# A change to a kernel

A Trainium2 kernel in raw Bass. Each change is traced through the code before it is run; then its result is given, and at the end why.

## The inputs

From the reference program:

~~~python
kernel_name = 'mk_adj_ffn_d2_adj_r2_33fd1d'
~~~

The reference program's inputs, by name, type and shape:

~~~text
x: float32 [128, 64, 128]
adj: float32 [128, 64, 64]
L0_gnn_weight: float32 [128, 128]
L0_gnn_bias: float32 [128]
L0_ffn_ln1_w: float32 [128]
L0_ffn_ln2_w: float32 [128]
L0_ffn_wq: float32 [128, 128]
L0_ffn_wk: float32 [64, 128]
L0_ffn_wv: float32 [64, 128]
L0_ffn_wo: float32 [128, 128]
L0_ffn_router_w: float32 [8, 128]
L0_ffn_w1: float32 [8, 341, 128]
L0_ffn_w2: float32 [8, 128, 341]
L0_ffn_w3: float32 [8, 341, 128]
L1_gnn_weight: float32 [128, 128]
L1_gnn_bias: float32 [128]
L1_ffn_router_w1: float32 [128, 64]
L1_ffn_router_b1: float32 [64]
L1_ffn_router_w2: float32 [64, 6]
L1_ffn_router_b2: float32 [6]
L1_ffn_expert_w1: float32 [6, 128, 128]
L1_ffn_expert_b1: float32 [6, 128]
L1_ffn_expert_w2: float32 [6, 128, 128]
L1_ffn_expert_b2: float32 [6, 128]
L1_ffn_expert_w3: float32 [6, 128, 128]
L1_ffn_expert_b3: float32 [6, 128]
~~~

## The kernel

This version passes the check below. Parts that the changes do not touch are left out, as marked.

~~~python
from contextlib import ExitStack
import numpy as np
import concourse.bass as bass
from concourse import mybir
P = 128
NB, NN, C = 128, 64, 128
TOK = NB * NN
TG = 4
GT = TG * P
NG = TOK // GT
GR = GT // NN
NH, HD = 4, 32
# ... lines 13 to 15 left out
NE1, RH = 6, 64
# ... lines 17 to 22 left out
C_ID, C_COS, C_SIN, C_MASK = 0, 128, 192, 256
# ... lines 24 to 27 left out
def constants():
# ... lines 29 to 34 left out
    c[:, C_COS:C_COS + NN] = np.tile(np.cos(emb).T, (NH, 1))
    c[:, C_SIN:C_SIN + NN] = np.tile((np.sin(emb) * sign).T, (NH, 1))
# ... lines 37 to 48 left out
        self.sem, self.names = sem, names.split()
    def at(self, name, g):
        return g * len(self.names) + (self.names.index(name) + 1)
# ... lines 52 to 55 left out
def exists(g):
    return not isinstance(g, int) or 0 <= g < NG
def build(nc, x, adj_t, gnn0_w, gnn0_b, ln1, ln2, wqkv, wo, router0, w13, w2, gnn1_w, gnn1_b,
# ... lines 59 to 62 left out
    V, S, T, G = nc.vector, nc.scalar, nc.tensor, nc.gpsimd
# ... lines 64 to 67 left out
    def first(g):
        return isinstance(g, int) and g == 0
    with ExitStack() as whole:
# ... lines 71 to 74 left out
        sb, sem = sb_in(whole), sem_in(whole)
        banks = [whole.enter_context(nc.psum_tensor(f"bank{i}", [P, 512], f32)) for i in range(8)]
# ... lines 77 to 93 left out
        with ExitStack() as ctx:
            sb, sem = sb_in(ctx), sem_in(ctx)
            f_all = sb("f_all", [P, NG * TG, C])
            gw, gb, wo_sb = sb("gw", [P, C]), sb("gb", [P, C]), sb("wo_sb", [P, C])
# ... lines 98 to 103 left out
            xn, adjt, tT, hp = (sb(n, [P, TG, C]) for n in ("xn", "adjt", "tT", "hp"))
# ... lines 105 to 119 left out
            lg, top, topi = sb("lg", [P, TG, 8]), sb("top", [P, TG, 8]), sb("topi", [P, TG, 8], u32)
# ... lines 121 to 129 left out
            ld_x, ld_adj, ld_w, ld_big, ld_w2 = (sem(n) for n in ("ld_x", "ld_adj", "ld_w", "ld_big", "ld_w2"))
            zeroed = sem("zeroed")
            dve_w, pool_w = sem("dve_w"), sem("pool_w")
            dve_t, pe_t = sem("dve_t"), sem("pe_t")
            B_DEG, B_GNNT, B_GNN, B_HT, B_V = 7, 1, 4, 5, 5
            B_PQ, B_PQS, B_PK, B_PKS = 3, 7, 2, 1
            B_PRT, B_Y = (2, 3), (0, 1)
            B_YT, B_WO, B_F2T, B_LOGITS, B_RANK = 3, 2, 2, 1, 0
# ... lines 138 to 143 left out
            router = Steps(sem("router"), "lg top dtop topi topf carb oh sel rk ohr slotf ssum slot keep car")
# ... lines 145 to 175 left out
            def pair(g, p):
                return (g // 2 + 1) * 16 if isinstance(g, int) else (g - p) * 8 + 16
            def stream(g, t):
                return base_all[:, bass.ds(g * TG + t, 1), :].rearrange("p o c -> p (o c)")
            with nc.Block() as block:
# ... lines 181 to 269 left out
                                pool.wait_ge(router.sem, router.at("lg", g - 1))
# ... lines 271 to 298 left out
                def _(act):
# ... lines 300 to 349 left out
                    def exp(g):
                        if g is not None:
# ... lines 352 to 354 left out
                            for t in range(TG):
                                for h in range(NH):
                                    last = S.activation(pr[:, t, h, :], sc[:, t, h, :], ACT.Exp, scale=SCALE,
                                                        bias=nmx[:, t * NH + h:t * NH + h + 1])
# ... lines 359 to 417 left out
                def _(dve):
# ... lines 419 to 473 left out
                    def x1_(g):
                        if g is not None:
                            dve.wait_ge(at["gnn"], g + 1)
                            V.tensor_tensor(base_all[:, bass.ds(g * TG, TG), :], banks[B_GNN][:, :].rearrange("p (t c) -> p t c", t=TG),
                                            base_all[:, bass.ds(g * TG, TG), :], ALU.add).then_inc(at["x1"], 1)
# ... lines 479 to 511 left out
                    def rope(g, dst, bank, col, projected, done, used):
                        if g is not None:
# ... lines 514 to 516 left out
                            V.tensor_tensor(dst[:, :].rearrange("p (g t) -> p g t", g=GR),
                                            banks[bank][:, :].rearrange("p (g t) -> p g t", g=GR),
                                            cst[:, col:col + NN].unsqueeze(1).broadcast_to([P, GR, NN]), ALU.mult).then_inc(done, 1)
# ... lines 520 to 564 left out
                    def f2_(g):
                        if g is not None:
# ... lines 567 to 571 left out
                            V.tensor_tensor(f2[:, :, :], banks[B_WO][:, :].rearrange("p (t c) -> p t c", t=TG),
                                            f_all[:, bass.ds(g * TG, TG), :], ALU.add).then_inc(at["f2"], 1)
                    def base(g):
                        if g is not None:
                            dve.wait_ge(at["f2"], g + 1)
                            V.tensor_tensor(base_all[:, bass.ds(g * TG, TG), :], f2[:, :, :], base_all[:, bass.ds(g * TG, TG), :], ALU.add).then_inc(at["base"], 1)
# ... lines 578 to 583 left out
                    def lg_(g):
                        if g is not None:
                            dve.wait_ge(at["rms"], g + 1)
                            dve.wait_ge(at["logits"], g + 1)
                            V.tensor_tensor(lg[:, :, :], banks[B_LOGITS][:, 0:TG * NN].rearrange("p (t e) -> p t e", t=TG)[:, :, 0:8],
                                            rr2[:, :].unsqueeze(2).broadcast_to([P, TG, 8]), ALU.mult).then_inc(router.sem, 1)
                    def top_(g):
                        if g is not None:
                            dve.wait_ge(router.sem, router.at("lg", g))
# ... lines 593 to 607 left out
                    def oh_(g):
                        if g is not None:
                            dve.wait_ge(router.sem, router.at("topf", g))
                            V.tensor_tensor(oh[:, :, :, :], topf[:, :, :].unsqueeze(3).broadcast_to([P, TG, 2, 8]),
                                            iota8.unsqueeze(1).unsqueeze(1).broadcast_to([P, TG, 2, 8]), ALU.is_equal).then_inc(router.sem, 1)
# ... lines 613 to 635 left out
                    def dtop_(g):
                        if g is not None:
# ... lines 638 to 640 left out
                            V.tensor_tensor(dtop[:, :, :], top[:, :, :], top[:, :, 0:1].broadcast_to([P, TG, 8]), ALU.subtract).then_inc(router.sem, 1)
# ... lines 642 to 654 left out
                    def gate(g):
                        if g is not None:
                            dve.wait_ge(at["rec"], g + 1)
                            V.tensor_tensor(gates_all[:, bass.ds(g, 1), :].rearrange("p o (t k) -> p (o t) k", k=2), etop[:, :, 0:2],
                                            rec[:, :].unsqueeze(2).broadcast_to([P, TG, 2]), ALU.mult).then_inc(at["gate"], 1)
                    def rk(g):
                        if g is not None:
                            dve.wait_ge(at["rank"], g + 1)
                            V.tensor_tensor(rank[:, :, :], banks[B_RANK][:, 0:TG * 8].rearrange("p (t e) -> p t e", t=TG),
                                            cst[:, C_BASE:C_BASE + 8].unsqueeze(1).broadcast_to([P, TG, 8]), ALU.add).then_inc(router.sem, 1)
                    def ohr_(g):
                        if g is not None:
                            dve.wait_ge(router.sem, router.at("rk", g))
                            V.tensor_tensor(ohr[:, :, :, :], oh[:, :, :, :], rank[:, :, :].unsqueeze(2).broadcast_to([P, TG, 2, 8]), ALU.mult).then_inc(router.sem, 1)
# ... lines 669 to 672 left out
                    def slot(g, p):
                        if g is not None:
                            dve.wait_ge(router.sem, router.at("slotf", g))
                            if has(g - 2):
                                dve.wait_ge(scattered[p], pair(g, p) * (2 * TG) - 16 * 2 * TG)
                            V.tensor_copy(slot_now0[p][:, :], slotf[:, :]).then_inc(router.sem, 1)
                            V.tensor_copy(slots_f[:, bass.ds(g, 1), :].rearrange("p o s -> p (o s)"), slotf[:, :]).then_inc(router.sem, 1)
# ... lines 680 to 745 left out
                def _(pe):
                    def deg_(g):
                        if g is not None:
                            if first(g):
                                pe.wait_ge(ld_w, 16 * 8)
                            pe.wait_ge(ld_adj, g * 32 + 32)
# ... lines 752 to 756 left out
                    def gnnT(g):
                        if g is not None:
                            pe.wait_ge(ld_adj, g * 32 + 32)
                            pe.wait_ge(at["xn"], g + 1)
# ... lines 761 to 768 left out
                    def gnn(g):
                        if g is not None:
# ... lines 771 to 773 left out
                            pe.wait_ge(at["tT"], g + 1)
# ... lines 775 to 894 left out
                    def logits(g):
                        if g is not None:
                            pe.wait_ge(at["f2Tc"], g + 1)
                            if exists(g + 2):
                                pe.wait_ge(at["tT"], g + 3)
# ... lines 900 to 921 left out
                    def warm7(g):
                        if exists(g - 1):
                            pe.wait_ge(router.sem, router.at("lg", g - 1))
                        elif exists(g + 1):
                            pe.wait_ge(at["tT"], g + 2)
# ... lines 927 to 995 left out
        with ExitStack() as ctx:
# ... lines 997 to 1000 left out
            prodT = sb("prodT", [P, 2, KC * P])
            ld = [sem(f"ld_slots{u}") for u in range(4)]
            st = [sem(f"st_slots{j}") for j in range(2)]
            padded, real = sem("padded"), sem("real_slots")
            pt = [sem(n) for n in ("pe_xT", "pe_h", "pe_prodT", "pe_y")]
            xT_done, h_done, prodT_done, y_done = pt
# ... lines 1007 to 1020 stand in the diff
            deg = [sb(f"deg{i}", [P, TG]) for i in range(2)]
            f3_hi = [sb(f"f3_hi{i}", [P, GT], f32r) for i in range(2)]
            f3_lo = [sb(f"f3_lo{i}", [P, GT], f32r) for i in range(2)]
            gateT = [sb(f"gateT{i}", [40, GT]) for i in range(2)]
            gateS = [sb(f"gateS{i}", [24, GT], f32r) for i in range(2)]
            gate_bc = [sb(f"gate_bc{i}", [P, NE1, GT]) for i in range(2)]
            ew1 = gate_bc[0][:, :, :].rearrange("p n t -> p (n t)")[:, 0:NE1 * C]
            x2a, x2, xn, xb, tT, f3, ob = (sb(n, [P, TG, C]) for n in ("x2a", "x2", "xn_c", "xb_c", "tT_c", "f3", "ob"))
            xscale = sb("xscale", [P, TG])
            upto = x2[:, :, :].rearrange("p t c -> p (t c)").rearrange("p (j e) -> p j e", e=8)
            work = x2a[:, :, :].rearrange("p t c -> p (t c)")
            below, reached, longer8 = work[:, 0:MB], work[:, MB:3 * MB].rearrange("p (n j) -> p n j", n=2), work[:, 192:320].rearrange("p (n a b) -> p n a b", n=2, a=8)
            passed, longer, order8, hit, hit_no = (work[:, 320 + n * 16:336 + n * 16].rearrange("p (n e) -> p n e", n=2) for n in range(5))
# ... lines 1034 to 1044 stand in the diff
            rk, ohr, gate = sb("rk", [P, TG, 2]), sb("ohr_c", [P, TG, 2, 8]), sb("gate", [P, TG, C])
            h1 = [sb(f"h1_{i}", [P, GT]) for i in range(3)]
            h2 = [f[:, :, :].rearrange("p t c -> p (t c)") for f in flat] + [act1[:, :, :].rearrange("p u c -> p (u c)")[:, 0:GT]]
            h2g = [w[:, :, :].rearrange("p u c -> p (u c)")[:, 0:GT] for w in (xs, ys, prod)]
            oT = prodT[:, :, :].rearrange("p u c -> p (u c)")[:, 0:GT]
            spare, spare2 = sb("spare_c", [P, 1]), sb("spare_d", [P, 8])
            ld_w, ld_adj = sem("ld_w1"), [sem(f"ld_adj_c{i}") for i in range(2)]
            zeroed, prepared = sem("zeroed1"), sem("prepared")
# ... lines 1053 to 1060 stand in the diff
            FIRST_M, LAST_M = 0, "m5"
            DEEP = 6
            EVEN = DEEP + DEEP % 2
            at = signals(sem, "pick held add0 add1 st0 mv0 var0 rstd0 scale xn xb aT tT gnn x3 "
                              "st1 mv1 var1 rstd1 f3 f3T hi lo rh rhr logits "
                              "etop ep gateT gTc eb oTc oT ob")
            per = {n[0].rstrip("012345"): Steps(sem("per_" + n[0]), " ".join(n)) for n in (
# ... lines 1068 to 1070 left out
                ("rb0", "rb1", "rb2", "rb4", "rb3", "rb5"),
                ("m0", "m1", "m2", "m3", "m4", "m5"),
                ("c0", "c1", "c2", "c3", "c4", "c5"))}
            router = Steps(sem("router"), "lg top dtop z zr pk dp topi e1 topf rk0 oh rk1 ohr gate ghi glo")
            def reused(engine, by, n, g):
                if n >= 3:
                    engine.wait_ge(per[by].sem, per[by].at(f"{by}{n - 3}", g))
                elif has(g - 1):
                    engine.wait_ge(per[by].sem, per[by].at(f"{by}{n + 3}", g - 1))
            def quarter(k, u):
                return (k // 4 + 1) * 16 if isinstance(k, int) else (k - u) * 4 + 16
# ... lines 1082 to 1089 left out
            def filled(g):
                return min(8 * TG * (g + 1), NBLK) if isinstance(g, int) else NBLK
            def later(g, n):
                return None if isinstance(g, int) and g < n else g
            def live(k, back):
                return not isinstance(k, int) or 0 <= k - back < NBLK
# ... lines 1096 to 1110 left out
            def pair(g, p):
                return (g // 2 + 1) * 16 if isinstance(g, int) else (g - p) * 8 + 16
            def stream(g, t):
                return base_all[:, bass.ds(g * TG + t, 1), :].rearrange("p o c -> p (o c)")
            with nc.Block() as block:
                @block.sync
                def _(sp):
                    row_reg = nc.alloc_register(mybir.EngineType.SP, "row")
                    def row_of(k):
                        sp.reg_load(row_reg, table[0:1, 1, bass.ds(k, 1)])
                        return sp.snap(row_reg, min_val=0, max_val=ROWS - P)
                    def block_of(k, u):
                        if live(k, 0):
                            if isinstance(k, int) and k == 0:
                                sp.wait_ge(scattered[0], 16 * TG * NG)
                            if isinstance(k, int) and k < NE0:
                                value = sp.value_load(due[0:1, k:k + 1], min_val=16 * 2 * TG * (NG // 2 - 1), max_val=16 * TG * NG)
                                row = k * REG * P
                            else:
                                if isinstance(k, int) and k == NE0:
# ... lines 1131 to 1137 left out
                            if isinstance(k, int) and k < NE0:
                                sp.wait_ge(scattered[1], value)
                            sp.dma_start(xs[:, u, :], slots_in[bass.ds(row, P), :]).then_inc(ld[u], 16)
                        if live(k, 8) and u % 2 == 1:
                            sp.wait_ge(y_copied, k - 7)
                            sp.dma_start(slots_out[bass.ds((k - 9) * P, 2 * P), :].rearrange("(t p) c -> p t c", p=P),
# ... lines 1144 to 1156 stand in the diff
                            sp.dma_start(gates_dram[p], gateT[p][32:32 + NE1, :]).then_inc(gates_stored, 16)
                    def gld(g, p):
                        if g is not None:
                            if has(g - 2):
                                sp.wait_ge(per["m"].sem, per["m"].at(LAST_M, g - 2))
                            sp.wait_ge(gates_stored, g * 16 + 16)
                            sp.dma_start(gate_bc[p][:, :, :], gates_dram[p].partition_broadcast(P)).then_inc(gates_loaded[p], 16)
                    def store(g):
                        if g is not None:
                            sp.wait_ge(at["ob"], g + 1)
                            sp.dma_start(out[bass.ds(g * GT, GT), :].rearrange("(t p) c -> p t c", p=P), ob[:, :, :]).then_inc(stored, 16)
# ... lines 1168 to 1172 left out
                    def zero_rows(e):
                        row = sp.value_load(fill[0:1, e:e + 1], min_val=0, max_val=ROWS - P)
                        sp.dma_start(slots_in[bass.ds(row, P), :], zrow[:, :]).then_inc(zero_fill, 16)
                    def block_and_adj(k, u):
                        block_of(k, u)
                        if isinstance(k, int) and k in (3, 5):
                            zero_rows(k - 3)
                            zero_rows(k - 2)
                        if isinstance(k, int) and LOOPED < k <= LOOPED + 2:
# ... lines 1182 to 1184 left out
                    sp.wait_ge(stored, 16 * NG)
                @block.gpsimd
                def _(pool):
                    def last_group():
                        G.memset(prod[:, :, HIDP:KC * P], 0.0).then_inc(padded, 1)
                        for n in range(2 * TG):
# ... lines 1191 to 1208 stand in the diff
                        G.tensor_tensor(deg_all[:, :], deg_all[:, :], mhalf[:, :], ALU.pow).then_inc(prepared, 1)
                        pool.wait_ge(ld_w, 16 * NW)
                        for high, w in ((ew1_hi, ew1), (rw1_hi, rw1), (eb3_hi, eb3)):
                            G.tensor_copy(high[:, :], w[:, :]).then_inc(prepared, 1)
                        pool.wait_ge(prepared, 4)
                        for low, w, high in ((ew1_lo, ew1, ew1_hi), (rw1_lo, rw1, rw1_hi), (eb3_s, eb3, eb3_hi)):
                            G.tensor_tensor(low[:, :], w[:, :], high[:, :].bitcast(f32), ALU.subtract).then_inc(prepared, 1)
                        pool.wait_ge(prepared, 7)
                        G.tensor_copy(eb3_s[0:16, :], eb3_hi[0:16, :].bitcast(f32)).then_inc(prepared, 1)
                        pool.wait_ge(prepared, 8)
                    def gt(n, g, p):
                        if g is not None:
                            if n == 0:
                                if isinstance(g, int) and g < 5:
# ... lines 1223 to 1229 left out
                                G.tensor_tensor(spare[:, :], mhalf[:, 0:1], mhalf[:, 0:1], ALU.add).then_inc(at["held"], 1)
                            if isinstance(g, int) and g < 2:
                                pool.wait_ge(y_copied, 40 + 2 * n if g == 0 else 72 + 2 * n if n < 4 else LOOPED + 1 + n)
                            G.indirect_dma_start(out=rows[p][:, n, :], out_offset=None, in_=slots_out[0:filled(g) * P, :],
                                                 in_offset=bass.IndirectOffsetOnAxis(ap=slot_now[p][:, n:n + 1], axis=0),
                                                 bounds_check=filled(g) * P - 1).then_inc(gathered[p], 16)
                    def xb_(g):
                        if g is not None:
# ... lines 1238 to 1240 left out
                            G.tensor_tensor(xb[:, :, :], x2[:, :, :], gb[:, :].unsqueeze(1).broadcast_to([P, TG, C]), ALU.add).then_inc(at["xb"], 1)
                    def rstd0(g):
                        if g is not None:
# ... lines 1244 to 1246 left out
                            G.tensor_tensor(rs_a[:, :], var_a[:, :], mhalf[:, 0:TG], ALU.pow).then_inc(at["rstd0"], 1)
                    def rstd1(g):
                        if g is not None:
# ... lines 1250 to 1252 left out
                            G.tensor_tensor(rs_b[:, :], var_b[:, :], mhalf[:, 0:TG], ALU.pow).then_inc(at["rstd1"], 1)
# ... lines 1254 to 1271 left out
                def _(act):
                    S.preload_act_table(ACT.Silu)
                    for e in range(NE0 // 2, NE0):
                        row = act.value_load(fill[0:1, e:e + 1], min_val=0, max_val=ROWS - P)
                        act.dma_start(slots_in[bass.ds(row, P), :], zrow[:, :]).then_inc(zero_fill2, 16)
                    def block_of(k, u):
                        if live(k, 2):
# ... lines 1279 to 1281 left out
                            S.activation(act1[:, u % 2, :], banks[1 + u % 2][:, 0:HIDP], ACT.Silu).then_inc(silu_done, 1)
                        if live(k, 3):
# ... lines 1284 to 1286 left out
                            S.activation(prodT[:, (u - 3) % 2, :], banks[5 + (u - 3) % 2][:, 0:KC * P], ACT.Copy).then_inc(prodT_copied, 1)
                        if live(k, 0):
# ... lines 1289 to 1291 left out
                            S.activation(xT_hi[:, u % 2, :], banks[0][:, 0:P], ACT.Copy).then_inc(hi_done, 1)
                    def ra(n, g):
                        if g is not None:
                            act.wait_ge(per["a"].sem, per["a"].at(f"a{n}", g))
                            reused(act, "b", n, g)
                            S.activation(h1[n % 3][:, :], banks[B_A[n]][:, :], ACT.Relu, bias=eb1[:, n:n + 1]).then_inc(per["ra"].sem, 1)
                    def rb(n, g):
                        if g is not None:
                            act.wait_ge(per["b"].sem, per["b"].at(f"b{n}", g))
                            reused(act, "m", n, g)
                            S.activation(h2[n % 3][:, :], banks[B_B[n]][:, :], ACT.Relu, bias=eb2[:, n:n + 1]).then_inc(per["rb"].sem, 1)
                    def tT_(g):
                        if g is not None:
# ... lines 1305 to 1311 stand in the diff
                            if has(g - 2):
                                act.wait_ge(per["a"].sem, per["a"].at("a5", g - 2))
                            S.activation(f3_hi[p][:, :], banks[B_F3T][:, :], ACT.Copy).then_inc(at["hi"], 1)
                    def rhr(g):
                        if g is not None:
# ... lines 1317 to 1323 stand in the diff
                            if has(g - 1):
                                act.wait_ge(router.sem, router.at("pk", g - 1))
                            S.activation(etop[:, :, :], dtop[:, :, :], ACT.Exp).then_inc(at["etop"], 1)
                    def ep_(g):
                        if g is not None:
                            act.wait_ge(router.sem, router.at("dp", g))
                            if has(g - 1):
                                act.wait_ge(router.sem, router.at("rk1", g - 1))
                            S.activation(ep[:, :], dp[:, :], ACT.Exp).then_inc(at["ep"], 1)
                    def gTc(g, p):
                        if g is not None:
                            act.wait_ge(at["gateT"], g + 1)
                            if has(g - 2):
                                act.wait_ge(gates_loaded[p], pair(g, p) - 16)
                                act.wait_ge(at["eb"], g - 1)
                            S.activation(gateT[p][32:40, :], banks[B_GATET][32:40, :], ACT.Copy)
                            S.activation(gateS[p][:, :], banks[B_GATET][0:24, :], ACT.Copy).then_inc(at["gTc"], 1)
                    def oTc(g):
                        if g is not None:
# ... lines 1343 to 1345 left out
                            S.activation(oT[:, :], banks[B_C][:, :], ACT.Copy).then_inc(at["oTc"], 1)
                    def body(g, p):
                        tT_(later(g[0], 1))
                        ra(0, g[1])
                        rb(5, g[2])
                        gTc(g[1], p[1])
                        ra(1, g[1])
                        rb(0, g[1])
                        ra(3, g[1])
                        oTc(g[2])
                        rb(1, g[1])
# ... lines 1357 to 1372 left out
                def _(dve):
# ... lines 1374 to 1412 left out
                    def x3_tile(t):
                        if t == 0:
                            dve.wait_ge(at["xb"], 1)
                        if t < TG - 1:
                            dve.wait_ge(tile_gnn, t + 1)
# ... lines 1418 to 1422 left out
                    def block_of(k, u):
                        if live(k, 1):
# ... lines 1425 to 1427 left out
                            if isinstance(k, int) and 0 <= k - AHEAD - 1 < TG:
                                t = k - AHEAD - 1
                                if t < TG - 1:
                                    dve.wait_ge(tile_aT, t + 1)
                                else:
                                    dve.wait_ge(at["aT"], 1)
                                V.tensor_copy(tT[:, t, :], banks[0][:, P:2 * P]).then_inc(tile_tT if t < TG - 1 else at["tT"], 1)
# ... lines 1435 to 1456 left out
                    def real_slots(step):
                        if step == 0:
                            V.tensor_tensor(lt, slots.unsqueeze(2).broadcast_to([P, NS, 8]),
                                            cst[:, C_BASE + 1:C_BASE + 9].unsqueeze(1).broadcast_to([P, NS, 8]), ALU.is_ge).then_inc(real, 1)
# ... lines 1461 to 1472 left out
                        elif step == 4:
                            dve.wait_ge(real, 7)
                            V.tensor_tensor(least, lt, at_row.unsqueeze(2).broadcast_to([P, NS, 8]), ALU.add).then_inc(real, 1)
                        elif step == 5:
                            dve.wait_ge(real, 8)
                            V.tensor_tensor(least, least, nblk[:, :].unsqueeze(1).broadcast_to([P, NS, 8]), ALU.min).then_inc(real, 1)
# ... lines 1479 to 1486 left out
                    def pick(g, p):
                        if g is not None:
                            if has(g - 2):
                                dve.wait_ge(gathered[p], pair(g, p) * (2 * TG) - 16 * 2 * TG)
                            V.tensor_copy(slot_now[p][:, :], slots_all[:, bass.ds(g, 1), :].rearrange("p o s -> p (o s)"))
                            V.tensor_copy(gate_now[p][:, :], gates_all[:, bass.ds(g, 1), :].rearrange("p o s -> p (o s)")).then_inc(at["pick"], 1)
                    def add0(g, p):
                        if g is not None:
                            dve.wait_ge(gathered[p], pair(g, p) * (2 * TG))
# ... lines 1496 to 1526 left out
                    def scale(g, p):
                        if g is not None:
                            dve.wait_ge(at["rstd0"], g + 1)
                            V.tensor_copy(deg[p][:, :], deg_all[:, bass.ds(g * TG, TG)])
                            V.tensor_tensor(xscale[:, :], rs_a[:, :], deg_all[:, bass.ds(g * TG, TG)], ALU.mult).then_inc(at["scale"], 1)
                    def xn_(g):
                        if g is not None:
                            dve.wait_ge(at["scale"], g + 1)
                            if has(g - 1):
                                dve.wait_ge(at["aT"], g)
                            for t in range(TG):
                                last = V.tensor_scalar(xn[:, t, :], x2[:, t, :], mv_a[:, t, 0:1], xscale[:, t:t + 1], ALU.subtract, ALU.mult)
                            last.then_inc(at["xn"], 1)
# ... lines 1540 to 1574 left out
                    def lo(g, p):
                        if g is not None:
                            dve.wait_ge(at["hi"], g + 1)
                            if has(g - 2):
                                dve.wait_ge(per["a"].sem, per["a"].at("a5", g - 2))
                            V.tensor_tensor(f3_lo[p][:, :], banks[B_F3T][:, :], f3_hi[p][:, :].bitcast(f32), ALU.subtract).then_inc(at["lo"], 1)
                    def m(n, g, p):
                        if g is not None:
                            dve.wait_ge(per["rb"].sem, per["rb"].at(f"rb{n}", g))
                            if n == FIRST_M:
                                dve.wait_ge(gates_loaded[p], pair(g, p))
                                if first(g):
                                    for j in range(2):
                                        dve.wait_ge(st[j], NBLK // 4 * 16)
                            reused(dve, "c", n, g)
                            V.tensor_tensor(h2g[n % 3][:, :], h2[n % 3][:, :], gate_bc[p][:, n, :], ALU.mult).then_inc(per["m"].sem, 1)
# ... lines 1591 to 1598 stand in the diff
                            held(3)
                            for t in range(TG):
                                last = V.max(top[:, t, :], lg[:, t, :])
                            last.then_inc(router.sem, 1)
                    def topi_(g):
                        if g is not None:
                            dve.wait_ge(router.sem, router.at("top", g))
                            held(4)
                            for t in range(TG):
                                last = V.max_index(topi[:, t, :], top[:, t, :], lg[:, t, :])
# ... lines 1609 to 1613 left out
                    def oh_(g):
                        if g is not None:
                            dve.wait_ge(router.sem, router.at("topf", g))
                            V.tensor_tensor(oh[:, :, :, :], topf[:, :, :].unsqueeze(3).broadcast_to([P, TG, 2, 8]),
                                            iota8.unsqueeze(1).unsqueeze(1).broadcast_to([P, TG, 2, 8]), ALU.is_equal).then_inc(router.sem, 1)
                    def dtop_(g):
                        if g is not None:
# ... lines 1621 to 1623 left out
                            V.tensor_tensor(dtop[:, :, :], top[:, :, :], top[:, :, 0:1].broadcast_to([P, TG, 8]), ALU.subtract).then_inc(router.sem, 1)
# ... lines 1625 to 1632 left out
                    def pk_(g):
                        if g is not None:
                            dve.wait_ge(router.sem, router.at("zr", g))
                            V.tensor_tensor(pk[:, :, :], etop[:, :, 0:2], zr[:, :].unsqueeze(2).broadcast_to([P, TG, 2]), ALU.mult).then_inc(router.sem, 1)
# ... lines 1637 to 1654 left out
                    def ohr_(g):
                        if g is not None:
                            dve.wait_ge(router.sem, router.at("rk1", g))
                            V.tensor_tensor(ohr[:, :, :, :], oh[:, :, :, :], rk[:, :, :].unsqueeze(3).broadcast_to([P, TG, 2, 8]), ALU.mult).then_inc(router.sem, 1)
# ... lines 1659 to 1664 left out
                    def ghi_(g):
                        if g is not None:
                            dve.wait_ge(router.sem, router.at("gate", g))
                            V.tensor_copy(gate[:, :, 0:32].bitcast(f32r).rearrange("p t (k e) -> p t k e", e=8)[:, :, 0:4:2, :],
                                          gate[:, :, 32:40].unsqueeze(2).broadcast_to([P, TG, 2, 8])).then_inc(router.sem, 1)
# ... lines 1670 to 1758 left out
                    def block_and_ahead(k, u):
                        block_of(k, u)
                        if isinstance(k, int):
# ... lines 1762 to 1764 left out
                    sweep(dve, body)
                @block.tensor
                def _(pe):
                    experts = [nc.alloc_register(mybir.EngineType.PE, f"expert{u}") for u in range(4)]
                    def expert(u):
                        return pe.snap(experts[u], min_val=0, max_val=NE0 - 1)
# ... lines 1771 to 1784 stand in the diff
                        if live(k, 4):
                            e = expert(u)
                            pe.wait_ge(prodT_copied, k - 3)
                            if live_prior(k, 5):
                                pe.wait_ge(y_copied, k - 4)
                            if isinstance(k, int) and k == 5:
                                pe.wait_ge(tabled, TABLE)
# ... lines 1792 to 1794 left out
                            for n in range(KC):
                                last = T.matmul(banks[7][:, 0:C], prodT[:, u % 2, n * P:(n + 1) * P],
                                                w2_sb[:, bass.ds(e * (KC * C) + n * C, C)], start=n == 0, stop=n == KC - 1)
                            last.then_inc(y_done, 1)
                        if live(k, 0):
                            pe.wait_ge(ld[u], quarter(k, u))
                            if live_prior(k, 1):
                                pe.wait_ge(lo_done, k)
                            if isinstance(k, int):
                                first_group(k - AHEAD)
                            T.transpose(banks[0][:, 0:P], xs[:, u, :], ident).then_inc(xT_done, 1)
                        if live(k, 1):
                            e, par = expert((u - 1) % 4), (u - 1) % 2
                            pe.wait_ge(lo_done, k)
                            if live_prior(k, 3):
                                pe.wait_ge(prod_done, k - 2)
                            for n in range(2):
                                for q, (xx, ww) in enumerate(((xT_hi, w13_hi), (xT_hi, w13_lo), (xT_lo, w13_hi))):
                                    last = T.matmul(banks[1 + 2 * n + par][:, 0:HIDP], xx[:, par, :],
                                                    ww[:, bass.ds(e * (2 * HIDP) + n * HIDP, HIDP)], start=q == 0, stop=q == 2)
                            last.then_inc(h_done, 1)
# ... lines 1816 to 1822 left out
                        if live(k, 0):
                            if isinstance(k, int) and k == NE0:
                                pe.wait_ge(tabled, TABLE + 2)
                            pe.reg_load(experts[u], table[0:1, 0, bass.ds(k, 1)])
                    def fill_up(n):
                        for k in range(n):
# ... lines 1829 to 1840 stand in the diff
                            pe.wait_ge(at["tT"], g + 1)
                            if exists(g - 2):
                                pe.wait_ge(per["rb"].sem, per["rb"].at("rb3", g - 2))
                            elif exists(g - 1):
                                pe.wait_ge(at["x3"], g)
                            for t in range(TG):
                                last = T.matmul(banks[B_GNN][:, t * P:(t + 1) * P], tT[:, t, :], gw[:, :], start=True, stop=True)
                            last.then_inc(at["gnn"], 1)
                    def f3T(g):
                        if g is not None:
                            pe.wait_ge(at["f3"], g + 1)
                            if exists(g - 1):
                                pe.wait_ge(per["rb"].sem, per["rb"].at("rb0", g - 1))
                            for t in range(TG):
                                last = T.transpose(banks[B_F3T][:, t * P:(t + 1) * P], f3[:, t, :], ident)
                            last.then_inc(at["f3T"], 1)
                    def rh(g, p):
                        if g is not None:
# ... lines 1859 to 1865 stand in the diff
                            pe.wait_ge(at["rhr"], g + 1)
# ... lines 1867 to 1873 stand in the diff
                            pe.wait_ge(router.sem, router.at("glo", g))
                            if exists(g - 1):
                                pe.wait_ge(per["rb"].sem, per["rb"].at("rb4", g - 1))
                            for t in range(TG):
                                last = T.transpose(banks[B_GATET][:, t * P:(t + 1) * P], gate[:, t, :], ident)
                            last.then_inc(at["gateT"], 1)
                    def a(n, g, p):
                        if g is not None:
                            if FIRST_F3 == f"a{n}":
                                pe.wait_ge(at["lo"], g + 1)
                            if n == 0:
                                pe.wait_ge(per["ra"].sem, per["ra"].at("ra2", g))
                            elif n == 1:
                                pe.wait_ge(router.sem, router.at("lg", g))
                            elif n == 3:
                                if exists(g - 1):
                                    pe.wait_ge(per["rb"].sem, per["rb"].at("rb5", g - 1))
                                elif exists(g - 2):
                                    pe.wait_ge(at["ob"], g - 1)
                            elif n == 4:
                                if exists(g - 1):
                                    pe.wait_ge(per["ra"].sem, per["ra"].at("ra4", g - 1))
                            elif n == 5:
                                pe.wait_ge(per["ra"].sem, per["ra"].at("ra1", g))
                            w = slice(n * C, (n + 1) * C)
                            for q, (ww, ff) in enumerate(((ew1_hi, f3_hi), (ew1_hi, f3_lo), (ew1_lo, f3_hi))):
                                last = T.matmul(banks[B_A[n]][:, :], ww[:, w], ff[p][:, :], start=q == 0, stop=q == 2)
                            last.then_inc(per["a"].sem, 1)
                    def b(n, g):
                        if g is not None:
                            pe.wait_ge(per["ra"].sem, per["ra"].at(f"ra{n}", g))
# ... lines 1905 to 1909 left out
                            elif n == 3:
                                if exists(g + 1):
                                    pe.wait_ge(at["x3"], g + 2)
                                elif exists(g - 1):
                                    pe.wait_ge(per["rb"].sem, per["rb"].at("rb3", g - 1))
                            elif n == 4:
                                pe.wait_ge(per["rb"].sem, per["rb"].at("rb1", g))
                            elif n == 5:
                                if exists(g - 1):
                                    pe.wait_ge(at["ob"], g)
                                else:
                                    pe.wait_ge(per["ra"].sem, per["ra"].at("ra3", g))
                            T.matmul(banks[B_B[n]][:, :], ew2[:, n * C:(n + 1) * C], h1[n % 3][:, :], start=True, stop=True).then_inc(per["b"].sem, 1)
                    def c(n, g):
                        if g is not None:
                            pe.wait_ge(per["m"].sem, per["m"].at(f"m{n}", g))
                            if n == 0:
                                pe.wait_ge(per["rb"].sem, per["rb"].at("rb2", g))
                            T.matmul(banks[B_C][:, :], ew3[:, n * C:(n + 1) * C], h2g[n % 3][:, :], start=n == 0, stop=False).then_inc(per["c"].sem, 1)
# ... lines 1929 to 1932 left out
                    def oT_(g):
                        if g is not None:
                            pe.wait_ge(at["oTc"], g + 1)
                            if exists(g + 1):
                                pe.wait_ge(per["ra"].sem, per["ra"].at("ra3", g + 1))
# ... lines 1938 to 1975 left out
def laid_out(inp):
    a = {k: np.ascontiguousarray(v) for k, v in inp.items()}
    half = HD // 2
# ... lines 1979 to 1990 left out
    return dict(
        x=a["x"].reshape(TOK, C),
        adj_t=a["adj"].transpose(0, 2, 1).reshape(TOK, NN),
# ... lines 1994 to 1998 left out
        gnn1_w=a["L1_gnn_weight"], gnn1_b=a["L1_gnn_bias"],
        r1_w1=a["L1_ffn_router_w1"], r1_b1=a["L1_ffn_router_b1"].reshape(RH, 1),
        r1_w2=r2, r1_b2=a["L1_ffn_router_b2"],
# ... lines 2002 to 2016 left out
~~~

## The check

Each version is built for the chip and then run in the instruction-level simulator with its race detector on. The run must end, and the outputs must be finite and agree with the reference within bounds. A version can fail by a data race, a semaphore race, a deadlock, NaN or inf, wrong values, a read of memory that it has not written, or a refusal by the build. The simulator fills memory that was never written with NaN and refuses most reads of bytes that still belong to an earlier tile.

## Change 1, to the kernel above

~~~diff
--- before.py
+++ after.py
@@ -1007,14 +1007,14 @@
             hi_done, silu_done, prodT_copied = sem("hi_done"), sem("silu_done"), sem("prodT_copied")
             lo_done, prod_done, y_copied = sem("lo_done"), sem("prod_done"), sem("y_copied")
             gw, gb = sb("gw1", [P, C]), sb("gb1", [P, C])
-            rw1, rw1_hi, rw1_lo = sb("rw1", [P, RH]), sb("rw1_hi", [P, RH], f32r), sb("rw1_lo", [P, RH], f32r)
-            rb1, rw2, rb2 = sb("rb1", [RH, 1]), sb("rw2", [RH, 8]), sb("rb2", [P, 8])
+            rw1, rw1_hi, rw1_lo = sb("rw1", [P, P]), sb("rw1_hi", [P, P], f32r), sb("rw1_lo", [P, P], f32r)
+            rb1, rw2, rb2 = sb("rb1", [P, 1]), sb("rw2", [P, 8]), sb("rb2", [P, 8])
             ew1_hi, ew1_lo = sb("ew1_hi", [P, NE1 * C], f32r), sb("ew1_lo", [P, NE1 * C], f32r)
             ew2, ew3 = sb("ew2", [P, NE1 * C]), sb("ew3", [P, NE1 * C])
             eb1, eb2 = sb("eb1", [P, NE1]), sb("eb2", [P, NE1])
             eb3, eb3_hi, eb3_s = sb("eb3", [24, C]), sb("eb3_hi", [24, C], f32r), sb("eb3_s", [24, C], f32r)
             mhalf = sb("mhalf1", [P, NG * TG])
-            adjt = [sb(f"adjt_c{i}", [P, TG, C]) for i in range(2)]
+            adjt = [sb(f"adjt_c{i}", [P, TG, NN]) for i in range(2)]
             rows = [sb(f"expert_rows{i}", [P, 2 * TG, C]) for i in range(2)]
             slot_now = [sb(f"slot_c{i}", [P, 2 * TG], u32) for i in range(2)]
             gate_now = [sb(f"gate_c{i}", [P, 2 * TG]) for i in range(2)]
@@ -1034,11 +1034,11 @@
             row_no, n_passed, nth, exp_no, real_no, shift = (work[:, 400 + n * 2:402 + n * 2] for n in range(6))
             entry = work[:, 412:416].rearrange("p (r n) -> p r n", r=2)
             tabled, TABLE = sem("tabled"), 20
-            tile_aT, tile_tT, tile_gnn = sem("tile_aT"), sem("tile_tT"), sem("tile_gnn")
+            tile_half, tile_aT, tile_tT, tile_gnn = sem("tile_half"), sem("tile_aT"), sem("tile_tT"), sem("tile_gnn")
             AHEAD = LOOPED + 8
             st_a, mv_a, var_a, rs_a = sb("st_c", [P, TG, 6]), sb("mv_c", [P, TG, 2]), sb("var_c", [P, TG]), sb("rs_c", [P, TG])
             st_b, mv_b, var_b, rs_b = sb("st_d", [P, TG, 6]), sb("mv_d", [P, TG, 2]), sb("var_d", [P, TG]), sb("rs_d", [P, TG])
-            rhT = sb("rhT", [RH, GT])
+            rhT = sb("rhT", [P, GT])
             lg, top, topi = sb("lg_c", [P, TG, 8]), sb("top_c", [P, TG, 8]), sb("topi_c", [P, TG, 8], u32)
             topf, oh, dtop, etop = sb("topf_c", [P, TG, 2]), sb("oh_c", [P, TG, 2, 8]), sb("dtop_c", [P, TG, 8]), sb("etop_c", [P, TG, 8])
             z, zr, pk, dp, ep, e1 = sb("z_c", [P, TG]), sb("zr", [P, TG]), sb("pk", [P, TG, 2]), sb("dp", [P, TG]), sb("ep", [P, TG]), sb("e1", [P, TG])
@@ -1053,8 +1053,8 @@
             gathered = [sem(f"gathered{i}") for i in range(2)]
             gates_loaded = [sem(f"gates_loaded{i}") for i in range(2)]
             gates_stored, stored = sem("gates_stored"), sem("stored")
-            NW = 14
-            B_AT, B_GNN, B_F3T, B_RH, B_LOGITS, B_GATET = 2, 6, 5, 2, 7, 0
+            NW = 17
+            B_AT, B_GNN, B_F3T, B_RH, B_LOGITS, B_GATET = (2, 0), 6, 5, 2, (7, 2), 0
             B_A, B_B = (5, 7, 5, 3, 4, 7), (5, 0, 1, 6, 0, 3)
             B_C, B_OT = 1, 3
             FIRST_F3 = "rh"
@@ -1144,13 +1144,9 @@
                                          ys[:, u - 1:u + 1, :]).then_inc(st[u // 2], 16)
                     def lda(g, p):
                         if g is not None:
-                            if first(g):
-                                sp.wait_ge(zeroed, 2)
                             if has(g - 2):
                                 sp.wait_ge(at["aT"], g - 1)
-                            src = adj_t[bass.ds(g * GT, GT), :].rearrange("(t b m) n -> b m t n", b=2, m=NN)
-                            for k in range(2):
-                                sp.dma_start(adjt[p][k * NN:(k + 1) * NN, :, k * NN:(k + 1) * NN], src[k]).then_inc(ld_adj[p], 16)
+                            sp.dma_start(adjt[p][:, :, :], adj_t[bass.ds(g * GT, GT), :].rearrange("(t p) n -> p t n", p=P)).then_inc(ld_adj[p], 16)
                     def gst(g, p):
                         if g is not None:
                             sp.wait_ge(at["gTc"], g + 1)
@@ -1191,18 +1187,16 @@
                             G.indirect_dma_start(
                                 out=slots_in, out_offset=bass.IndirectOffsetOnAxis(ap=slot_now0[1][:, n:n + 1], axis=0),
                                 in_=flat[1][:, n // 2, :], in_offset=None, bounds_check=ROWS - 1).then_inc(scattered[1], 16)
-                            if n in (1, 3):
-                                G.memset(adjt[n // 2][:, :, :], 0.0).then_inc(zeroed, 1)
-                            elif n == 5:
+                            if n == 5:
                                 G.memset(gate[:, :, :], 0.0).then_inc(zeroed, 1)
                     def weights():
                         G.memset(mhalf[:, :], -0.5).then_inc(padded, 1)
                         G.memset(rb2[:, :], -1e30).then_inc(zeroed, 1)
                         G.memset(eb3[:, :], 0.0).then_inc(zeroed, 1)
                         pool.wait_ge(padded, 2)
-                        pool.wait_ge(zeroed, 5)
-                        for dst, src in ((gw[:, :], gnn1_w), (gb[:, :], gnn1_b.partition_broadcast(P)), (rw1[:, :], r1_w1),
-                                         (rb1[:, :], r1_b1), (rw2[:, :], r1_w2), (rb2[:, 0:NE1], r1_b2.partition_broadcast(P)),
+                        pool.wait_ge(zeroed, 3)
+                        for dst, src in ((gw[:, :], gnn1_w), (gb[:, :], gnn1_b.partition_broadcast(P)), (rw1[:, 0:RH], r1_w1), (rw1[:, RH:P], r1_w1),
+                                         (rb1[0:RH, :], r1_b1), (rb1[RH:P, :], r1_b1), (rw2[0:RH, :], r1_w2), (rw2[RH:P, :], r1_w2), (rb2[:, 0:NE1], r1_b2.partition_broadcast(P)),
                                          (ew1[:, :], e_w1), (ew2[:, :], e_w2), (ew3[:, :], e_w3), (eb1[:, :], e_b1), (eb2[:, :], e_b2),
                                          (eb3[0:NE1, :], e_b3), (eb3[8:8 + NE1, :], e_b3), (eb3[16:16 + NE1, :], e_b3)):
                             pool.dma_start(dst, src).then_inc(ld_w, 16)
@@ -1305,7 +1299,9 @@
                             act.wait_ge(at["aT"], g + 1)
                             if has(g - 1):
                                 act.wait_ge(at["gnn"], g)
-                            S.activation(tT[:, :, :], banks[B_AT][:, :], ACT.Copy).then_inc(at["tT"], 1)
+                            for b in range(2):
+                                last = S.activation(tT[:, :, b * NN:(b + 1) * NN], banks[B_AT[b]][:, 0:TG * NN].rearrange("p (t n) -> p t n", t=TG), ACT.Copy)
+                            last.then_inc(at["tT"], 1)
                     def hi(g, p):
                         if g is not None:
                             act.wait_ge(at["f3T"], g + 1)
@@ -1317,7 +1313,7 @@
                             act.wait_ge(at["rh"], g + 1)
                             if has(g - 1):
                                 act.wait_ge(at["logits"], g)
-                            S.activation(rhT[:, :], banks[B_RH][0:RH, :], ACT.Relu, bias=rb1[:, :]).then_inc(at["rhr"], 1)
+                            S.activation(rhT[:, :], banks[B_RH][:, :], ACT.Relu, bias=rb1[:, :]).then_inc(at["rhr"], 1)
                     def etop_(g):
                         if g is not None:
                             act.wait_ge(router.sem, router.at("dtop", g))
@@ -1591,8 +1587,10 @@
                     def lg_(g):
                         if g is not None:
                             dve.wait_ge(at["logits"], g + 1)
-                            V.tensor_tensor(lg[:, :, :], banks[B_LOGITS][:, 0:TG * 8].rearrange("p (t e) -> p t e", t=TG),
-                                            rb2[:, :].unsqueeze(1).broadcast_to([P, TG, 8]), ALU.add).then_inc(router.sem, 1)
+                            for j in range(2):
+                                last = V.tensor_tensor(lg[:, j:TG:2, :], banks[B_LOGITS[j]][:, 0:TG * 4].rearrange("p (t e) -> p t e", t=TG // 2),
+                                                       rb2[:, :].unsqueeze(1).broadcast_to([P, TG // 2, 8]), ALU.add)
+                            last.then_inc(router.sem, 1)
                     def top_(g):
                         if g is not None:
                             dve.wait_ge(router.sem, router.at("lg", g))
@@ -1771,14 +1769,16 @@
                     def first_group(t):
                         if t == 0:
                             pe.wait_ge(prepared, 8)
-                            pe.wait_ge(ld_adj[0], 32)
+                            pe.wait_ge(ld_adj[0], 16)
                             pe.wait_ge(at["xn"], 1)
                         if 1 <= t < TG:
                             pe.wait_ge(tile_tT, t)
                         elif t == TG:
                             pe.wait_ge(at["tT"], 1)
                         if 0 <= t < TG:
-                            T.matmul(banks[0][:, P:2 * P], xn[:, t, :], adjt[0][:, t, :], start=True, stop=True).then_inc(tile_aT if t < TG - 1 else at["aT"], 1)
+                            T.matmul(banks[0][:, P:P + NN], xn[0:NN, t, :], adjt[0][0:NN, t, :], start=True, stop=True).then_inc(tile_half, 1)
+                            pe.wait_ge(tile_half, t + 1)
+                            T.matmul(banks[0][:, P + NN:2 * P], xn[NN:P, t, :], adjt[0][NN:P, t, :], start=True, stop=True).then_inc(tile_aT if t < TG - 1 else at["aT"], 1)
                         if 1 <= t <= TG:
                             T.matmul(banks[0][:, 2 * P:3 * P], tT[:, t - 1, :], gw[:, :], start=True, stop=True).then_inc(tile_gnn if t < TG else at["gnn"], 1)
                     def block_of(k, u):
@@ -1829,12 +1829,16 @@
                             T.matmul(banks[3][:, 0:2 * P], ident, cst[:, 0:2 * P], start=True, stop=True)
                     def aT(g, p):
                         if g is not None:
-                            pe.wait_ge(ld_adj[p], pair(g, p) * 2)
+                            pe.wait_ge(ld_adj[p], pair(g, p))
                             pe.wait_ge(at["xn"], g + 1)
                             if exists(g - 1):
-                                pe.wait_ge(at["rhr"], g)
-                            for t in range(TG):
-                                last = T.matmul(banks[B_AT][:, t * P:(t + 1) * P], xn[:, t, :], adjt[p][:, t, :], start=True, stop=True)
+                                pe.wait_ge(router.sem, router.at("lg", g - 1))
+                            if exists(g - 2):
+                                pe.wait_ge(per["rb"].sem, per["rb"].at("rb4", g - 2))
+                            for t in range(TG):
+                                for b in range(2):
+                                    last = T.matmul(banks[B_AT[b]][:, t * NN:(t + 1) * NN], xn[b * NN:(b + 1) * NN, t, :],
+                                                    adjt[p][b * NN:(b + 1) * NN, t, :], start=True, stop=True)
                             last.then_inc(at["aT"], 1)
                     def gnn(g):
                         if g is not None:
@@ -1859,7 +1863,7 @@
                             if FIRST_F3 == "rh":
                                 pe.wait_ge(at["lo"], g + 1)
                             for q, (ww, ff) in enumerate(((rw1_hi, f3_hi), (rw1_hi, f3_lo), (rw1_lo, f3_hi))):
-                                last = T.matmul(banks[B_RH][0:RH, :], ww[:, :], ff[p][:, :], start=q == 0, stop=q == 2)
+                                last = T.matmul(banks[B_RH][:, :], ww[:, :], ff[p][:, :], start=q == 0, stop=q == 2)
                             last.then_inc(at["rh"], 1)
                     def logits(g):
                         if g is not None:
@@ -1867,7 +1871,8 @@
                             if exists(g - 1):
                                 pe.wait_ge(per["ra"].sem, per["ra"].at("ra5", g - 1))
                             for t in range(TG):
-                                last = T.matmul(banks[B_LOGITS][:, t * 8:t * 8 + 8], rhT[:, t * P:(t + 1) * P], rw2[:, :], start=True, stop=True)
+                                half = slice(t % 2 * RH, (t % 2 + 1) * RH)
+                                last = T.matmul(banks[B_LOGITS[t % 2]][:, t // 2 * 8:t // 2 * 8 + 8], rhT[half, t * P:(t + 1) * P], rw2[half, :], start=True, stop=True)
                             last.then_inc(at["logits"], 1)
                     def gateT_(g):
                         if g is not None:
~~~

### Trace

**Step 1. Hunks in order.**
- 1007: `rw1`, `rw1_hi`, `rw1_lo` become [128,128]; `rb1`, `rw2` get 128 partitions; `adjt` shrinks to [128,4,64].
- 1034: new semaphore `tile_half`; `rhT` becomes [128,512].
- 1053: `NW` 14→17; `B_AT` = (2,0); `B_LOGITS` = (7,2).
- 1144: `lda` issues one DMA; the `zeroed` ≥ 2 wait goes.
- 1191: two `adjt` memsets go; `zeroed` wait 5→3; router weights are loaded twice.
- 1305: `tT_` copies from banks 2 and 0.
- 1317: `rhr` covers 128 partitions.
- 1591: `lg_` reads banks 7 and 2.
- 1771: `first_group` uses two row-tile matmuls into bank 0, with `tile_half` between.
- 1829: `aT` writes banks 2 and 0; the `rhr` wait is replaced by `lg(g-1)` and `rb4(g-2)`.
- 1859: `rh` writes 128 partitions.
- 1867: `logits` alternates between banks 7 and 2.

**Step 2. Counts.** The DMA list is gw, gb, rw1×2, rb1×2, rw2×2, rb2, ew1, ew2, ew3, eb1, eb2, eb3×3: 2+6+1+3+2+3 = 17, matching `16 * NW`. `zeroed` is now incremented by `gate`, `rb2` and `eb3`: 3. `ld_adj[p]` gains 16 per group; `pair(g,p)` gives 16 for g=0, 32 for g=2, 128 for g=15, each the count after that group's single load. The removed `zeroed` ≥ 2 wait guarded the memsets. It may also have delayed the first `adjt` write until earlier-phase bytes were free; the call site of `lda` (lines 1182 to 1184) is left out. SBUF grows by 3×256 bytes per partition and shrinks by 2×1024.

**Step 3. Graph values.** Token row = t·128 + p with p = b·64 + m, so `adjt[p][b*64+m, t, n]` holds what the old diagonal block held. The DMA fills every element, so no zero fill is needed. `aT` gives out[c,n] = Σ_m xn[b·64+m,t,c]·adj, placed at bank `B_AT[b]`, columns t·64 to t·64+63 (t=3: 192–255). `tT_` reads `0:TG*NN` = 0–255, all written, into `tT[:, t, b*64+n]`. This is the old layout. Each matmul is start and stop, so a cleared written-bit harms nothing.

**Step 4. Router values.** `rw1` columns 64–127 repeat 0–63, so bank 2 partitions 64–127 repeat the hidden units; `rb1` and `rw2` are repeated likewise. Tile t=0 goes to bank 7 columns 0–7, t=1 to bank 2 columns 0–7, t=2 to bank 7 columns 8–15, t=3 to bank 2 columns 8–15. `lg[:, j:TG:2, :]` with j=0 takes tiles 0 and 2 from bank 7 columns 0–15, and j=1 takes tiles 1 and 3 from bank 2. The mapping agrees. Both operands of every half matmul start at the same partition, 0 or 64.

**Step 5. Row tiles sharing a bank.** The Trainium skill, "PSUM — Partial Sum Buffer", states that two TensorE writes from different row tiles must not touch one bank at once. In `aT`, rows 0–63 always go to bank 2 and rows 64–127 to bank 0. In `logits`, rows 0–63 go to bank 7 and rows 64–127 to bank 2. In `first_group` both halves hit bank 0, and `pe.wait_ge(tile_half, t + 1)` separates them (values 1 to 4 for t=0 to 3). The increment sits on the matmul itself. Between trips, `pe.wait_ge(tile_tT, t)` orders the next rows 0–63 write after the previous rows 64–127 write. The half matmul's neighbours in bank 0 are full-array: the `gnn` matmul and the transpose. They are not a second row tile of the same mode.

**Step 6. Bank 2.** Users per group: `aT(g)`, `tT_(g)`, `rh(g)`, `rhr(g)`, and now `logits(g)`, `lg_(g)`.
- `logits(g)` after `rhr(g)`'s read: `pe.wait_ge(at["rhr"], g + 1)`.
- `lg_(g)` after `logits(g)`: `dve.wait_ge(at["logits"], g + 1)`, incremented by the last matmul, and matmuls complete in program order.
- `aT(g+1)` after `lg_(g)`: the new `router.at("lg", g - 1)` wait. It also implies the removed `rhr` wait through logits.
- `rh(g)` after `tT_(g)`: through tT → gnn → x3 → f3 → f3T → `at["lo"]`.
- `rh(g+1)` follows `aT(g+1)`, which follows `lg_(g)`.

The `lg` increment is only on the j=1 instruction; the j=0 read of bank 7 precedes it in VectorE's strict FIFO queue, and `a(1,g)` waits on `lg`.

**Step 7. Bank 0, earlier users against `aT(g)`.** Bank 0 also holds `gateT_`, `B_B[1]` and `B_B[4]`. `body` on ScalarE runs `tT_(g[0])` ahead of `gTc(g[1])` and `rb(1, g[1])`, where g[0] leads g[1] and g[1] leads g[2]. The last bank-0 reader before `aT(g)` is `rb4` of an earlier group, and `rb4(g-2)` is awaited. `rb4(g-2)` follows `b4(g-2)`, which waits `rb1(g-2)`. The index fits the passing `gnn(g)`, which waits `rb3(g-2)` for bank 6, while `b(3,g)` waits `x3` of g+1. So the front stages of g run between the expert stages of g-2 and g-1.

**Step 8. Bank 0, later users against `tT_(g)`.** Does anything order `gateT_(g-1)`'s transposes after `tT_(g)`'s new read of bank 0? The printed waits of `gateT_(g-1)` are `router.at("glo", g-1)` and `rb4(g-2)`. Neither names `tT`. The order must come from TensorE program order: if `gnn(g)`, with `pe.wait_ge(at["tT"], g + 1)`, is issued before `gateT_(g-1)`, the gap is closed. The TensorE body (lines 1938 to 1975) is left out. The printed waits give partial evidence. `aT(g)` waits `lg(g-1)`, and `gateT_(g-1)` needs the eighteen-step router chain from `lg` to `glo`. ScalarE places `tT_(g[0])` three calls before `gTc(g[1])`, with `ra(0, g[1])` between. Both are consistent with the order aT, gnn, gateT, without proving it. A second chain is possible through `etop`/`ep` on ScalarE, depending on left-out lines 1357 to 1372.

**Step 9. Hand-over from the block phase.** `tT_(later(g[0], 1))` skips g=0, so `aT(1)` is the first new write to bank 0, and `exists(-1)` is false, so no `rb4` wait applies. The earlier bank-0 readers are the `xT_hi`/`xT_lo` copies and group 0's `tT` and `x3` tiles. TensorE waits `lo_done` in `block_of`, and `aT(1)` waits `lg(0)`, which descends from `x3(0)` and `tT(0)`. Group 0's readers are covered by that chain; the VectorE `xT_lo` lines are left out.

**Step 10. Deadlock.** `lg_(g-1)` needs `logits(g-1)` issued before `aT(g)` on TensorE, and must not sit behind something needing `aT(g)` on VectorE. `xn_(g+1)` waits `at["aT"]` for g. On ScalarE, `tT_(g)` precedes `ra(0,g-1)`; `logits(g-1)` needs `rhr(g-1)` and `ra5(g-2)`, and `rhr(g-1)` already preceded `aT(g)`. `a(1,g-1)` waits `lg(g-1)` in the same trip, so `lg` falls early. No cycle shows in the printed lines; both engine bodies are left out.

**Step 11. Weighing.** Counts, indices and values agree, and no printed line yields a certain fault. The riskiest new access is the use of bank 0 by `aT`/`tT_`. Its front side is closed by `pe.wait_ge(per["rb"].sem, per["rb"].at("rb4", g - 2))`. Its back side against `gateT_(g-1)` depends on `gnn`'s `at["tT"]` wait coming first. If that order does not hold, a PSUM data race comes first; a deadlock at the `lg` wait is the lesser possibility. The forecast is a pass.

Verdict before the run: it passes the check (chance of passing: 62 in 100).

### Result

The version passed the check. It also gave the right result on a Trainium2 chip.

## Why change 1 passed

A near version failed with a data race:

~~~text
PsumBankConflict: PSUM bank conflict (core 0): PE WRITE(bank0) and the earlier PE WRITE(bank0) both use PSUM bank 0, partitions 0-31, and nothing orders them: the earlier instruction is PE instruction #3682 and engine PE is only synchronized with PE instructions through #3669. PSUM collision: two Tensor Engine matmuls from different row tiles (stationary operands at SBUF partitions 0 and 64, tiling mode 64x128) write the same PSUM bank quadrant (partitions 0-127 and 0-127) without ordering. The PE array runs different row tiles of one tiling mode concurrently; on trn2 this is NRT error 1004 (PSUM_COLLISION) at 4 or more fp32 columns per matmul and silently wrong sums at 1-2 columns.
[cut]
~~~

From that version to this one:

~~~diff
--- before.py
+++ after.py
@@ -1035,5 +1035,5 @@
             entry = work[:, 412:416].rearrange("p (r n) -> p r n", r=2)
             tabled, TABLE = sem("tabled"), 20
-            tile_aT, tile_tT, tile_gnn = sem("tile_aT"), sem("tile_tT"), sem("tile_gnn")
+            tile_half, tile_aT, tile_tT, tile_gnn = sem("tile_half"), sem("tile_aT"), sem("tile_tT"), sem("tile_gnn")
             AHEAD = LOOPED + 8
             st_a, mv_a, var_a, rs_a = sb("st_c", [P, TG, 6]), sb("mv_c", [P, TG, 2]), sb("var_c", [P, TG]), sb("rs_c", [P, TG])
@@ -1777,5 +1777,7 @@
                             pe.wait_ge(at["tT"], 1)
                         if 0 <= t < TG:
-                            T.matmul(banks[0][:, P:P + NN], xn[0:NN, t, :], adjt[0][0:NN, t, :], start=True, stop=True)
+                            T.matmul(banks[0][:, P:P + NN], xn[0:NN, t, :], adjt[0][0:NN, t, :], start=True, stop=True).then_inc(tile_half, 1)
+                            pe.wait_ge(tile_half, t + 1)
+                            T.matmul(banks[0][:, P + NN:2 * P], xn[NN:P, t, :], adjt[0][NN:P, t, :], start=True, stop=True).then_inc(tile_aT if t < TG - 1 else at["aT"], 1)
                         if 1 <= t <= TG:
                             T.matmul(banks[0][:, 2 * P:3 * P], tT[:, t - 1, :], gw[:, :], start=True, stop=True).then_inc(tile_gnn if t < TG else at["gnn"], 1)
@@ -1802,7 +1804,4 @@
                                 first_group(k - AHEAD)
                             T.transpose(banks[0][:, 0:P], xs[:, u, :], ident).then_inc(xT_done, 1)
-                            if isinstance(k, int) and 0 <= k - AHEAD < TG:
-                                t = k - AHEAD
-                                T.matmul(banks[0][:, P + NN:2 * P], xn[NN:P, t, :], adjt[0][NN:P, t, :], start=True, stop=True).then_inc(tile_aT if t < TG - 1 else at["aT"], 1)
                         if live(k, 1):
                             e, par = expert((u - 1) % 4), (u - 1) % 2
~~~

The most fragile place was `first_group`, where both halves of the adjacency matmul write `banks[0]`: `xn[0:NN, t, :]` from SBUF partition 0 and `xn[NN:P, t, :]` from partition 64. The Trainium skill, "PSUM — Partial Sum Buffer", states that different row tiles may not use one bank at once and that software must order them; the message states the same rule. Here the first matmul carries `.then_inc(tile_half, 1)` and `pe.wait_ge(tile_half, t + 1)` (1 to 4) holds the second until the first completes. `pe.wait_ge(tile_tT, t)` orders the next trip's first half.

The near version had no such semaphore. It issued the second half after `T.transpose(banks[0][:, 0:P], xs[:, u, :], ident)`, relying on queue order with full-array work in between. The checker did not count that as ordering and reported two PE writes to bank 0 with stationary operands at partitions 0 and 64. Among the printed lines only `first_group` writes bank 0 with a half-row matmul from partition 0, and the repair changes only its two halves, so these are the writes reported; t=0 is likely, where only the transpose separates them. Whether the transpose would have kept them apart on a chip: not run.

The old kernel needed no guard, since its single matmul spanned all 128 rows. `aT` and `logits` send each row half to its own bank.

The trace in hindsight. Step 5 decided it, quoting `pe.wait_ge(tile_half, t + 1)`. Step 11 ranked bank 0 in `aT`/`tT_` as riskier; the near version's failure lay in `first_group`.

Step 8 is false in "eighteen-step router chain from `lg` to `glo`": the list holds 17 names, `lg` to `glo` inclusive.

Steps 2, 7, 8, 9 and 10 rested partly on left-out lines: the `lda` call site, the engine bodies and the `xT_lo` copy. The pass with the race detector on settles those doubts for this run: no race of `gateT_` against `tT_` on bank 0, no early `adjt` write, no deadlock at the `lg` wait.

To carry over. When a 128-row matmul is split into halves whose operands start at partitions 0 and 64, check that the halves write different PSUM banks or quadrants, or that a wait that implies the first matmul's completion, or an explicit drain of TensorE, stands before the second. In this case a full-array instruction issued between them was not accepted as ordering.
